# A change to a kernel

A Trainium2 kernel in Tile. Each change is traced through the code before it is run; then its result is given, and at the end why.

## The kernel

This version passes the check below. Parts that the changes do not touch are left out, as marked.

~~~python
from contextlib import ExitStack
import concourse.bass as bass
import concourse.tile as tile
from concourse import mybir
from concourse._compat import with_exitstack
from concourse.masks import make_identity
F32 = mybir.dt.float32
I32 = mybir.dt.int32
BF16 = mybir.dt.bfloat16
AF = mybir.ActivationFunctionType
OP = mybir.AluOpType
AX = mybir.AxisListType
PSUM = bass.MemoryType.PSUM
DRAM = bass.MemoryType.DRAM
P = 128
# ... lines 16 to 19 left out
def kernel_body(
    ctx: ExitStack,
    tc: tile.TileContext,
    x: bass.AP,
    src: bass.AP,
    dst: bass.AP,
    edge_type: bass.AP,
    node_type: bass.AP,
    Wk: bass.AP,
    bk: bass.AP,
    Wq: bass.AP,
    bq: bass.AP,
    Wv: bass.AP,
    bv: bass.AP,
    Wa: bass.AP,
    ba: bass.AP,
    rel_pri: bass.AP,
    rel_att: bass.AP,
    rel_msg: bass.AP,
    skip: bass.AP,
    ln_g: bass.AP,
    ln_b: bass.AP,
    gW: bass.AP,
    att_src: bass.AP,
    att_dst: bass.AP,
    g_bias: bass.AP,
    gamma: bass.AP,
    beta: bass.AP,
    out: bass.AP,
):
    nc = tc.nc
    N, D = x.shape
    E = src.shape[0]
    T = Wk.shape[0]
    R, H = rel_pri.shape
    DK = D // H
    FC = D // P
    BN = P - 2
    NB = -(-N // BN)
    LAST = N - (NB - 1) * BN
    NJ = 7
# ... lines 61 to 68 left out
    assert D == 256 and H == 4 and DK == 64 and R < 7 and N < 8191 - BN
    assert WHOLE + 1 == NJ and NB <= 50 and REST <= 14 * P and NT % G == 0 and TC <= P and SL * SC == EL
    pers = ctx.enter_context(tc.tile_pool(name="pers", bufs=1))
    dram = ctx.enter_context(tc.tile_pool(name="dram", bufs=1, space=DRAM))
    key_d = dram.tile([1, EL + 2], F32, name="key_d")
    dst_d = dram.tile([1, EL + 2], F32, name="dst_d")
    row_d = dram.tile([1, EL], BF16, name="row_d")
    prev_d = dram.tile([1, EL], F32, name="prev_d")
    next_d = dram.tile([1, EL], F32, name="next_d")
    wprev_d = dram.tile([1, NT], F32, name="wprev_d")
    wnext_d = dram.tile([1, NT], F32, name="wnext_d")
    prev0_d = dram.tile([1, EL], F32, name="prev0_d")
# ... lines 81 to 88 stand in the diff
    AV = D + 2
    def dap(t, offset, ap):
        a = t[:, :]
        return bass.AP(tensor=a.tensor, offset=a.offset + offset, ap=ap)
    def bcast(a, n, parts=P):
        return bass.AP(tensor=a.tensor, offset=a.offset, ap=[[0, parts], [1, n]])
    ident = pers.tile([P, P], F32, name="ident")
    make_identity(nc, ident)
    ones = pers.tile([P, P], F32, name="ones")
    nc.vector.memset(ones, 1.0)
    ipart_i = pers.tile([P, 1], I32, name="ipart_i")
    nc.gpsimd.iota(ipart_i, pattern=[[0, 1]], base=0, channel_multiplier=1)
    ipart = pers.tile([P, 1], F32, name="ipart")
    nc.vector.tensor_copy(ipart, ipart_i)
    ifree_i = pers.tile([P, P], I32, name="ifree_i")
    nc.gpsimd.iota(ifree_i, pattern=[[1, P]], base=0, channel_multiplier=0)
    ifree = pers.tile([P, P], F32, name="ifree")
    nc.vector.tensor_copy(ifree, ifree_i)
# ... lines 107 to 109 left out
    same = pers.tile([P, NT], F32, name="same")
    start = pers.tile([P, NT, 2], BF16, name="start")
    blk = pers.tile([1, NT], I32, name="blk")
    idx = pers.tile([P, NT, 2], I32, name="idx")
# ... lines 114 to 118 left out
    def norm_stats(pool, a, tag):
        st = pool.tile([P, nc.vector.BN_STATS_DIM], F32, name="st_" + tag)
        nc.vector.bn_stats(out=st, in_=a)
        mv = pool.tile([P, nc.vector.BN_AGGR_DIM], F32, name="mv_" + tag)
        nc.vector.bn_aggr(out=mv, in_=st)
        rs = pool.tile([P, 1], F32, name="rs_" + tag)
        nc.scalar.activation(rs, mv[:, 1:2], AF.Sqrt, bias=eps_t)
        nc.vector.reciprocal(rs, rs)
        return mv[:, 0:1], rs
    def rows_of(b):
        return LAST if b == NB - 1 else BN
    def load_rows(t, a, b):
        n = rows_of(b)
        nc.sync.dma_start(t[1 : n + 1], a[b * BN : b * BN + n, :])
    def store_rows(a, b, t, eng=None):
        n = rows_of(b)
        (eng or nc.sync).dma_start(a[b * BN : b * BN + n, :], t[1 : n + 1])
    def load_types(pool, b):
        t = pool.tile([P, P], I32, name="ntype")
        n = rows_of(b)
        nc.gpsimd.memset(t, -1)
        nc.sync.dma_start(
            t[:, 1 : n + 1], bass.AP(tensor=node_type.tensor, offset=node_type.offset + b * BN, ap=[[0, P], [1, n]])
        )
        oh = pool.tile([T, P], F32, name="ntype_oh")
        nc.vector.tensor_scalar(oh, t[:T], ipart[:T], None, op0=OP.is_equal)
        return t, oh
    def by_type(pool, psum, a, nt, tag):
        ps = psum.tile([P, FC, P], F32, name="nps")
        for c in range(FC):
            nc.tensor.transpose(ps[:, c, :], a[:, c * P : (c + 1) * P], ident)
        m = pool.tile([P, T, FC, P], F32, name=tag)
        for t in range(T):
            nc.vector.scalar_tensor_tensor(
                m[:, t], nt[:, None, :].to_broadcast([P, FC, P]), float(t), ps, op0=OP.is_equal, op1=OP.mult
            )
        return m
    def linear_rows(ps, m, W, oh, bias):
        for t in range(T):
            for c in range(FC):
                nc.tensor.matmul(ps, m[:, t, c, :], W[:, t, c, :], start=(t == 0 and c == 0), stop=False)
# ... lines 160 to 167 stand in the diff
    C = G
    NC = NT // C
    cont = l0c.tile([P, NC], F32, name="cont")
    target = l0c.tile([P, NC], F32, name="target")
    with ExitStack() as st:
        scores = st.enter_context(tc.tile_pool(name="scorep", bufs=1))
        sbig = st.enter_context(tc.tile_pool(name="sbig", bufs=1))
        swork = st.enter_context(tc.tile_pool(name="swork", bufs=2))
        nconst = st.enter_context(tc.tile_pool(name="nconst", bufs=1))
        nwork = st.enter_context(tc.tile_pool(name="nwork", bufs=2))
        ps_t = st.enter_context(tc.tile_pool(name="ps_t", bufs=1, space=PSUM))
        ps_n = st.enter_context(tc.tile_pool(name="ps_n", bufs=6, space=PSUM))
        W = NJ * P
        RR = 50
        full_rest = REST // P
        def load_edges(a, fill, name):
            t = sbig.tile([P, NJ, P], I32, name=name, tag=name)
            nc.gpsimd.memset(t[:, NJ - 1, :], fill)
            nc.sync.dma_start(
                t[:, :WHOLE, :].rearrange("q j p -> q (j p)"),
                bass.AP(tensor=a.tensor, offset=a.offset, ap=[[WHOLE * P, P], [1, WHOLE * P]]),
            )
            o = a.offset + WHOLE * P * P
            nc.sync.dma_start(
                t[RR : RR + full_rest, NJ - 1, :], bass.AP(tensor=a.tensor, offset=o, ap=[[P, full_rest], [1, P]])
            )
            n = REST - full_rest * P
            if n:
                nc.sync.dma_start(
                    t[RR + full_rest : RR + full_rest + 1, NJ - 1, :n],
                    bass.AP(tensor=a.tensor, offset=o + full_rest * P, ap=[[n, 1], [1, n]]),
                )
            return t
        NONE = 8191
        dst_s = load_edges(dst, NONE, "dst_s")
        typ_s = load_edges(edge_type, 7, "typ_s")
        src_s = load_edges(src, 0, "src_s")
        def load_w(pool, W, name):
            t = pool.tile([P, T, FC, D], F32, name=name)
            for i in range(T):
                nc.scalar.dma_start(t[:, i], W[i].rearrange("(c p) o -> p c o", p=P))
            return t
        def load_b(pool, b, name):
# ... lines 211 to 218 stand in the diff
            rows = slice((h % 2) * DK, (h % 2 + 1) * DK)
            nc.scalar.dma_start(ra_s[rows, h // 2], rel_att[:, h].rearrange("r d e -> d r e"))
            nc.scalar.dma_start(rm_s[rows, h // 2], rel_msg[:, h].rearrange("r d e -> d r e"))
        pri = nconst.tile([P, R, H], F32, name="pri")
        nc.scalar.dma_start(pri.rearrange("p r h -> p (r h)"), bcast(rel_pri, R * H))
        nc.vector.tensor_scalar(pri, pri, 1.0 / float(DK) ** 0.5, None, op0=OP.mult)
        for h in range(H):
            rows = slice((h % 2) * DK, (h % 2 + 1) * DK)
            nc.vector.tensor_tensor(
                ra_s[rows, h // 2], ra_s[rows, h // 2], pri[rows, :, h : h + 1].to_broadcast([DK, R, DK]), op=OP.mult
            )
        ntr_i = sbig.tile([NB, P], I32, name="ntr_i")
        nc.gpsimd.memset(ntr_i, -1)
        nc.sync.dma_start(
            ntr_i[: NB - 1, 1 : BN + 1],
            bass.AP(tensor=node_type.tensor, offset=node_type.offset, ap=[[BN, NB - 1], [1, BN]]),
        )
        nc.sync.dma_start(
            ntr_i[NB - 1 : NB, 1 : LAST + 1],
            bass.AP(tensor=node_type.tensor, offset=node_type.offset + (NB - 1) * BN, ap=[[LAST, 1], [1, LAST]]),
        )
        ntr = sbig.tile([NB, P], F32, name="ntr")
        nc.vector.tensor_copy(ntr, ntr_i)
        nt_c = ps_n.tile([P, NB], F32, name="nps")
        nc.tensor.transpose(nt_c, ntr, ident[:NB, :NB])
        sk = sbig.tile([P, T], F32, name="sk")
        nc.sync.dma_start(sk, bcast(skip, T))
        nc.scalar.activation(sk, sk, AF.Sigmoid)
        nc.vector.memset(alpha, 0.0)
        for t in range(T):
            one = swork.tile([P, NB], F32, name="one")
# ... lines 250 to 294 stand in the diff
            dst_f = sbig.tile([P, NJ, P], F32, name="dst_f", tag="dst_f")
            nc.vector.tensor_copy(dst_f, dst_s)
            past = sbig.tile([P, NB + 1], F32, name="past")
            flat = dst_f.rearrange("q j p -> q (j p)")
            for b in range(NB):
                if b % 2:
                    junk = sort_s[:, 0, :]
                    nc.vector.tensor_scalar(
                        junk, flat, float(b * BN), 0.0, op0=OP.is_ge, op1=OP.add, accum_out=past[:, b : b + 1]
                    )
                else:
                    junk = sort_s[:, 1, :]
                    edge = swork.tile([P, 1], F32, name="edge", bufs=4)
                    nc.gpsimd.memset(edge, 0.5 - b * BN)
                    nc.scalar.activation(junk, flat, AF.Sign, bias=edge, accum_out=past[:, b : b + 1])
            nc.vector.tensor_scalar(past[:, 0:NB:2], past[:, 0:NB:2], float(W), 0.5, op0=OP.add, op1=OP.mult)
            nc.vector.tensor_scalar(past[:, NB:], dst_f[:, NJ - 1, 0:1], 0.0, None, op0=OP.mult)
            num_ps = ps_n.tile([NB, 2], F32, name="nps")
            nc.tensor.matmul(num_ps[:, 0:1], past[:, 0:NB], ones[:, 0:1], start=True, stop=True)
            nc.tensor.matmul(num_ps[:, 1:2], past[:, 1:], ones[:, 0:1], start=True, stop=True)
            num = sbig.tile([NB, 2], F32, name="num")
            nc.vector.tensor_copy(num, num_ps)
            last = sbig.tile([NB, 1], F32, name="last")
            nc.vector.tensor_scalar(last, ipart[:NB], float(NB - 1), float(P * W - E), op0=OP.is_equal, op1=OP.mult)
            nc.vector.tensor_add(num[:, 1:2], num[:, 1:2], last)
            npad = sbig.tile([NB, 1], I32, name="npad")
            nc.vector.tensor_sub(npad, num[:, 0:1], num[:, 1:2])
            nc.vector.tensor_scalar(npad, npad, P - 1, None, op0=OP.bitwise_and)
            nc.vector.tensor_scalar(npad, npad, -1.0, float(P), op0=OP.mult, op1=OP.add)
            nc.vector.tensor_scalar(npad, npad, P - 1, None, op0=OP.bitwise_and)
            npad_f = sbig.tile([NB, 1], F32, name="npad_f")
            nc.vector.tensor_copy(npad_f, npad)
            fill = sbig.tile([NB, 1], F32, name="fill")
            nc.vector.tensor_scalar(fill, ipart[:NB], float(BN), float(BN - 1 - NONE), op0=OP.mult, op1=OP.add)
            inside = sbig.tile([NB, P], F32, name="inside")
            nc.vector.tensor_scalar(inside, ifree[:NB], npad_f, fill, op0=OP.is_lt, op1=OP.mult)
            nc.vector.tensor_scalar(dst_s[:NB, NJ - 1, :], inside, float(NONE), None, op0=OP.add)
            B = [sort_s[:, i, :].rearrange("q (j p) -> q j p", p=P) for i in range(2)]
            A = [sort_s[:, 2, :], sbig.tile([P, W], F32, name="cols1", tag="cols1")]
            word = B[0].bitcast(I32)
# ... lines 335 to 338 left out
            nc.vector.memset(A[1][:, NT:], 1.0)
            place = sbig.tile([P, P], I32, name="place")
            nc.gpsimd.iota(place, pattern=[[1, P]], base=0, channel_multiplier=P)
            gray = sbig.tile([P, P], I32, name="gray")
            nc.vector.tensor_scalar(gray, place, 1, None, op0=OP.logical_shift_right)
            nc.vector.tensor_tensor(gray, gray, place, op=OP.bitwise_xor)
            tile_no = sbig.tile([P, W], I32, name="tile_no", tag="tile_no")
            nc.gpsimd.iota(tile_no, pattern=[[1, W]], base=0, channel_multiplier=0)
            gray_t = sbig.tile([P, W], I32, name="gray_t", tag="gray_t")
            nc.vector.tensor_scalar(gray_t, tile_no, 1, None, op0=OP.logical_shift_right)
            nc.vector.tensor_tensor(gray_t, gray_t, tile_no, op=OP.bitwise_xor)
            def sign(a, bit, shape, name):
                m = swork.tile(shape, I32, name=name, bufs=1)
                nc.vector.tensor_scalar(m, a, bit, 31, op0=OP.logical_shift_right, op1=OP.logical_shift_left)
# ... lines 353 to 375 left out
            def turn(parts):
                ps = ps_t.tile([P, 8 * P], F32, name="turn")
                for j in range(NJ):
                    nc.tensor.transpose(ps[:, j * P : (j + 1) * P], parts(j), ident)
                return ps[:, :W]
            first = swork.tile([P, P], I32, name="sign_r", bufs=1)
            nc.vector.tensor_scalar(first, place, 2, None, op0=OP.bitwise_xor)
            nc.vector.tensor_scalar(first, first, 1, 31, op0=OP.logical_shift_right, op1=OP.logical_shift_left)
            nc.vector.tensor_tensor(word, word, first[:, None, :].to_broadcast([P, NJ, P]), op=OP.bitwise_xor)
            now = 0
            for k in range(1, 8):
                for bit in range(k - 1, -1, -1):
                    in_rows(B[1 - now], B[now], 1 << bit)
                    now = 1 - now
                if k < 7:
                    word = B[now].bitcast(I32)
                    m = sign(gray, k, [P, P], "sign_r")
                    nc.vector.tensor_tensor(word, word, m[:, None, :].to_broadcast([P, NJ, P]), op=OP.bitwise_xor)
                if k in (4, 6):
                    yield
            for k in range(8, 18):
                yield
                ps = turn(lambda j: B[now][:, j, :])
                if k == 17:
                    nc.vector.tensor_scalar(gray_t, tile_no, 512, None, op0=OP.bitwise_xor)
                m = sign(gray_t, k - 8, [P, W], "sign_c")
                nc.vector.tensor_tensor(A[0].bitcast(I32), ps.bitcast(I32), m, op=OP.bitwise_xor)
                now = 0
                for bit in range(k - 8, -1, -1):
                    in_cols(A[1 - now], A[now], 1 << bit)
                    now = 1 - now
                yield
                ps = turn(lambda j: A[now][:, j * P : (j + 1) * P])
                ps = ps.rearrange("q (j s p) -> q j s p", s=2, p=P // 2)
                high = B[1].rearrange("q j (s p) -> q j s p", s=2)[:, :, 1, :]
                nc.vector.tensor_copy(high, ps[:, :, 1, :])
                v = B[0].rearrange("q j (s p) -> q j s p", s=2)
                nc.vector.tensor_tensor(v[:, :, 0, :], ps[:, :, 0, :], high, op=OP.min)
                nc.vector.tensor_tensor(v[:, :, 1, :], ps[:, :, 0, :], high, op=OP.max)
                now = 0
                for bit in range(5, -1, -1):
                    in_rows(B[1 - now], B[now], 1 << bit)
                    now = 1 - now
            def block_of(a, name):
                o = sbig.tile(list(a.shape), I32, name=name, tag="block")
                nc.vector.tensor_scalar(o, a, 1, None, op0=OP.logical_shift_right)
                nc.vector.tensor_scalar(o, o, 4162.0, None, op0=OP.mult)
                nc.vector.tensor_scalar(o, o, 18, None, op0=OP.logical_shift_right)
                nc.vector.tensor_scalar(o, o, float(NB - 1), None, op0=OP.min)
                return o
            def node_in_block(o, d, b, r):
                nc.vector.scalar_tensor_tensor(o, b, -float(BN), d, op0=OP.mult, op1=OP.add)
                far = sbig.tile(list(o.shape), F32, name="far", tag="far")
                nc.vector.tensor_scalar(far, r, 7.0, 1000.0, op0=OP.is_equal, op1=OP.mult)
# ... lines 430 to 433 left out
            ps = turn(lambda j: B[now][:, j, :])
            wr = B[now].rearrange("q j p -> q (j p)").bitcast(I32)
            wc = A[0][:, :NT].bitcast(I32)
            nc.vector.tensor_copy(A[0], ps)
            def field(w, shift, mask, shape, name, tag):
                o = sbig.tile(shape, I32, name=name, tag=tag)
                nc.vector.tensor_scalar(o, w, shift, mask, op0=OP.logical_shift_right, op1=OP.bitwise_and)
                return o
            edge_t = sbig.tile([1, 1], F32, name="edge_t")
# ... lines 443 to 454 left out
            key_i = sbig.tile([P, W], I32, name="key_i", tag="dst_s")
            nc.vector.tensor_scalar(key_i, wr, 13, None, op0=OP.logical_shift_right)
            key_f = sbig.tile([P, W], F32, name="key_f", tag="typ_s")
            nc.vector.tensor_copy(key_f, key_i)
            store(key_d, 1, key_f)
            other = sbig.tile([P, W], F32, name="other", tag="src_s")
            nc.vector.memset(other, 0.0)
            dr = field(wr, 16, NONE, [P, W], "dr", "dst_f")
            drf = sbig.tile([P, W], F32, name="drf", tag="cols1")
            rr = field(wr, 13, 7, [P, W], "rr", "tile_no")
            dlr = sbig.tile([P, W], F32, name="dlr", tag="gray_t")
            far = node_in_block(dlr, dr, block_of(dr, "br"), rr)
            nc.vector.scalar_tensor_tensor(drf, far, 16.0, dr, op0=OP.mult, op1=OP.add)
            store(dst_d, 1, drf)
# ... lines 469 to 475 stand in the diff
                (dst_d, drf, 0, prev_d, wprev_d),
                (dst_d, drf, 2, next_d, wnext_d),
            )):
# ... lines 479 to 485 stand in the diff
                nc.vector.tensor_reduce(whole, other.rearrange("q (j p) -> q j p", p=P), AX.X, OP.min)
                nc.sync.dma_start(dap(wd, 0, [[1, P], [P, NJ - 1]]), whole[:, : NJ - 1])
                nc.sync.dma_start(dap(wd, (NJ - 1) * P, [[1, P // 2], [1, 1]]), whole[: P // 2, NJ - 1 :])
            dc = field(wc, 16, NONE, [P, NT], "dc", "dst_s")
            rc = field(wc, 13, 7, [P, NT], "rc", "tile_no")
            bc = block_of(dc, "bc")
            nc.vector.tensor_copy(blk, bc[0:1])
            nc.vector.memset(same[:, 0:1], 0.0)
            nc.vector.tensor_tensor(same[:, 1:], bc[:, 1:], bc[:, : NT - 1], op=OP.is_equal)
            keyc = sbig.tile([P, NT], F32, name="keyc", tag="src_s")
            nc.vector.scalar_tensor_tensor(keyc, dc, 8.0, rc, op0=OP.mult, op1=OP.add)
            dlf = sbig.tile([P, NT], F32, name="dlf", tag="gray_t")
            node_in_block(dlf, dc, bc, rc)
            nc.vector.tensor_copy(dl, dlf)
            ends_in = sbig.tile([P, 3, NC], F32, name="ends_in")
# ... lines 501 to 503 left out
            ends_ps = ps_n.tile([P, 3, NC], F32, name="nps")
            for i, p in enumerate((0, P - 1, P - 1)):
                nc.tensor.matmul(
                    ends_ps[:, i, :], ident[:, p : p + 1].to_broadcast([P, P]), ends_in[:, i, :], start=True, stop=True
                )
            ends = sbig.tile([P, 3, NC], F32, name="ends")
            nc.vector.tensor_copy(ends, ends_ps)
            nc.vector.memset(cont, 0.0)
            nc.vector.tensor_tensor(cont[:, 1:], ends[:, 0, 1:], ends[:, 1, : NC - 1], op=OP.is_equal)
            nc.vector.tensor_tensor(target, ends[:, 0, :], ends[:, 1, :], op=OP.is_equal)
            nc.vector.tensor_tensor(target, target, cont, op=OP.mult)
            nc.vector.memset(target[:, NC - 1 :], 0.0)
            nc.vector.tensor_scalar(target, target, -1.0, 1.0, op0=OP.mult, op1=OP.add)
            nc.vector.tensor_tensor(target[:, 1:], target[:, 1:], ends[:, 2, : NC - 1], op=OP.mult)
            of_chunk = keyc[:, : NT - C].rearrange("p (c t) -> p c t", t=C)
            nc.vector.tensor_tensor(
                of_chunk, of_chunk, ends[:, 1, : NC - 1, None].to_broadcast([P, NC - 1, C]), op=OP.not_equal
            )
            nc.vector.memset(keyc[:, NT - C :], 1.0)
            nc.vector.tensor_tensor(dl0, keyc, dlf, op=OP.mult)
            nc.vector.tensor_scalar(idx[:, :, 1], wc, NONE, None, op0=OP.bitwise_and)
# ... lines 525 to 540 stand in the diff
        o = a if dtype == BF16 else pool.tile([P, G, P], dtype, name="nbe_oh")
        nc.vector.tensor_scalar(o, a, ipart, None, op0=OP.is_equal)
        return o
    def gather(to, table, index):
        nc.gpsimd.indirect_dma_start(
            out=to, out_offset=None, in_=table[:, :], in_offset=bass.IndirectOffsetOnAxis(ap=index, axis=0)
        )
    with ExitStack() as st:
        GT = 4
        NL, L = 12, 6
        cst = st.enter_context(tc.tile_pool(name="a0k", bufs=1))
        cp = st.enter_context(tc.tile_pool(name="a0c", bufs=1))
# ... lines 553 to 557 left out
        ring = cst.tile([P, NL, L + 1, D], F32, name="ring")
# ... lines 559 to 561 left out
        def gather_more():
            while gathered[0] < NT:
# ... lines 564 to 566 left out
                gather(
                    ring[:, t % NL, slot(t) : slot(t) + 2, :].rearrange("p a d -> p (a d)"), kv_d, idx[:, t, 0:1]
                )
                gathered[0] += 1
        def ordered(ins, mine, others):
            tc.declare_no_dep(ins.ins, group=others, reason="the TensorE reads q before it makes the sums")
            tc.add_to_no_dep_group(mine, ins.ins)
        top_row = cst.tile([P, 1], F32, name="top_row")
        keep = cst.tile([P, 1], F32, name="keep")
        nc.vector.tensor_scalar(top_row, ipart, 0.0, None, op0=OP.is_equal)
# ... lines 577 to 579 left out
        whole = cst.tile([1, 2, H, C], F32, name="whole")
# ... lines 581 to 590 left out
        def chain(c, res):
            keeps = cp.tile([P, 2, P], F32, name="keeps", bufs=2)
            for i, (d, wd) in enumerate(((prev0_d, wprev0_d), (next0_d, wnext0_d))):
# ... lines 594 to 603 left out
            for k in range(0, C, 8):
                t0 = c * C + k
                oh = []
                for i in range(0, 8, GT):
# ... lines 608 to 611 left out
                    oh.append(op.tile([P, GT, P], F32, name="nbe"))
                    nc.vector.tensor_scalar(oh[-1], near, ipart, None, op0=OP.is_equal)
                _, bs = nc.values_load_multi_w_load_instructions(
                    blk[0:1, t0 : t0 + 8],
                    engines=[mybir.EngineType.PE],
                    min_val=0,
                    max_val=NB - 1,
                    skip_runtime_bounds_check_because="blk is at most NB - 1",
# ... lines 620 to 646 left out
            x = pt.tile([P, P], F32, name="turn")
# ... lines 648 to 652 left out
            def scans(a, flags, whole, run, op0, op1, init, late):
                rev = lambda v, back: v[:, ::-1] if back else v
                one = [cp.tile([P, P], F32, name="one%d" % i) for i in range(2)]
# ... lines 656 to 658 left out
                ps = pt.tile([1, 2, H, C], F32, name="turn")
# ... lines 660 to 676 left out
                cps = pt.tile([P, 2], F32, name="turn")
# ... lines 678 to 708 left out
                mps = pt.tile([1, H, C], F32, name="turn")
# ... lines 710 to 726 left out
                dps = pt.tile([1, H, C], F32, name="turn")
# ... lines 728 to 731 left out
            x = pt.tile([P, P], F32, name="turn")
# ... lines 733 to 741 left out
                fps = pt.tile([P, H], F32, name="turn")
# ... lines 743 to 756 left out
        def bulk(c, w, factor):
            wvs, sums = {}, {}
            hot = {}
            def weigh(j):
# ... lines 761 to 766 left out
                for h in range(H):
                    cols = slice(h * DK, (h + 1) * DK)
# ... lines 769 to 783 left out
            if c:
                t = c * C - 1
                _, (at,) = nc.values_load_multi_w_load_instructions(
                    blk[0:1, t : t + 1],
                    engines=[mybir.EngineType.PE, mybir.EngineType.DVE],
                    min_val=0,
                    max_val=NB - 1,
                    skip_runtime_bounds_check_because="blk is at most NB - 1",
                )
                move = wp.tile([P, P], F32, name="move", bufs=1)
                nc.vector.tensor_scalar(
                    move, ifree, target[:, c : c + 1], top_row, op0=OP.is_equal, op1=OP.mult
                )
                a = QA[:, bass.ds(at, 1), :].rearrange("p a d -> p (a d)")
# ... lines 798 to 801 left out
                nc.vector.tensor_tensor(
                    moved[:, :D].rearrange("p (h e) -> p h e", h=H),
                    ps[:, :D].rearrange("p (h e) -> p h e", h=H),
                    factor[:, :, None].to_broadcast([P, H, DK]),
                    op=OP.mult,
                )
                nc.scalar.copy(moved[:, D:], ps[:, D:])
# ... lines 809 to 812 left out
            for j in range(C):
                t = c * C + j
                if j % 8 == 0:
                    _, bs = nc.values_load_multi_w_load_instructions(
                        blk[0:1, t : t + 8],
                        engines=[mybir.EngineType.DVE],
                        min_val=0,
                        max_val=NB - 1,
                        skip_runtime_bounds_check_because="blk is at most NB - 1",
# ... lines 822 to 839 left out
        for _ in chain(0, res):
            pass
        for c in range(NC):
            todo = bulk(c, res["w"], res.get("factor"))
            ahead = chain(c + 1, res) if c + 1 < NC else iter(())
            for k in range(C // 2):
                next(ahead, None)
                if k in (1, 3) or k % 2 and k > 4:
                    next(todo, None)
            for _ in todo:
                next(ahead, None)
            for _ in ahead:
                pass
    acc0 = QA[:, :NB, :]
    adst = pers.tile([P, NB, 3, 2 * H], BF16, name="adst")
    nc.vector.tensor_scalar(has, acc0[:, :, D + 1], 0.0, None, op0=OP.is_gt)
    nc.vector.tensor_scalar(nhas, acc0[:, :, D + 1], 0.0, None, op0=OP.is_equal)
# ... lines 857 to 859 left out
    with ExitStack() as st:
        cst = st.enter_context(tc.tile_pool(name="e0c", bufs=1))
        wk = st.enter_context(tc.tile_pool(name="e0w", bufs=3))
        pp = st.enter_context(tc.tile_pool(name="e0p", bufs=8, space=PSUM))
        wa_s, ba_s = load_w(cst, Wa, "wa_s"), load_b(cst, ba, "ba_s")
        gb_s = cst.tile([T, 2, D], F32, name="gb_s")
        nc.scalar.dma_start(gb_s[:, 0, :], ln_g)
        nc.scalar.dma_start(gb_s[:, 1, :], ln_b)
        gw_s = cst.tile([P, FC, D], F32, name="gw_s")
        nc.scalar.dma_start(gw_s, gW.rearrange("(c p) o -> p c o", p=P))
        asd = cst.tile([P, 2, D], F32, name="asd")
        nc.scalar.dma_start(asd[:, 0, :], bcast(att_src, D))
        nc.scalar.dma_start(asd[:, 1, :], bcast(att_dst, D))
        a_sd = cst.tile([P, NB, 2, H], F32, name="a_sd")
        XB = 4
        xbuf = cst.tile([P, XB, D], F32, name="xbuf")
        hbuf = cst.tile([P, XB, D], F32, name="hbuf")
        nc.gpsimd.memset(xbuf, 0.0)
        nc.gpsimd.memset(hbuf, 0.0)
        def block(b):
            ag = wk.tile([P, D], F32, name="ag")
            xb = xbuf[:, b % XB, :]
# ... lines 882 to 888 stand in the diff
            tr = pp.tile([P, D], F32, name="nps")
            linear_rows(tr, m, wa_s, oh, ba_s)
            gb = pp.tile([P, 2, D], F32, name="nps")
            nc.tensor.matmul(gb, oh, gb_s, start=True, stop=True)
            o = wk.tile([P, D], F32, name="o")
            nc.vector.tensor_scalar(o, hb, nalpha[:, b : b + 1], None, op0=OP.mult)
            nc.vector.scalar_tensor_tensor(o, tr, alpha[:, b : b + 1], o, op0=OP.mult, op1=OP.add)
            mean, rs = norm_stats(wk, o, "o")
            nc.vector.tensor_scalar(o, o, mean, rs, op0=OP.subtract, op1=OP.mult)
            nc.vector.tensor_mul(o, o, gb[:, 0, :])
            nc.vector.tensor_add(o, o, gb[:, 1, :])
            hn = wk.tile([P, D], F32, name="hn")
            nc.scalar.activation(hn, hb, AF.Copy, scale=nhas[:, b : b + 1])
# ... lines 902 to 904 left out
            nc.vector.tensor_add(xn, xb, o)
            mean, rs = norm_stats(wk, xn, "x")
            h2 = wk.tile([P, D], F32, name="h2")
            nc.vector.tensor_scalar(h2, xn, mean, rs, op0=OP.subtract, op1=OP.mult)
            nc.scalar.activation(h2, h2, AF.Relu)
            nc.vector.tensor_add(xn, xn, h2)
            store_rows(r_d, b, xn)
            yield
            hp = pp.tile([P, FC, P], F32, name="nps")
            for c in range(FC):
                nc.tensor.transpose(hp[:, c, :], h2[:, c * P : (c + 1) * P], ident)
            hT = wk.tile([P, FC, P], F32, name="hT")
            nc.scalar.copy(hT, hp)
            wp = pp.tile([P, D], F32, name="nps")
            for c in range(FC):
                nc.tensor.matmul(wp, hT[:, c, :], gw_s[:, c, :], start=(c == 0), stop=(c == FC - 1))
            xw = wk.tile([P, H, XW], F32, name="xw")
            nc.scalar.copy(xw[:, :, :DK], wp.rearrange("p (h e) -> p h e", h=H))
# ... lines 923 to 929 left out
            store_rows(xw_d, b, xw.rearrange("p h e -> p (h e)"))
        parts = []
        for b in range(NB + 3):
            if b < NB:
                parts.append(block(b))
# ... lines 935 to 941 left out
        for i in range(3):
            nc.vector.tensor_copy(adst[:, :, i, :], es)
            if i < 2:
                nc.vector.tensor_tensor(es, es, adst[:, :, i, :], op=OP.subtract)
# ... lines 946 to 951 left out
    with ExitStack() as st:
        GT = 4
        GC = C // GT
        DEEP = 2 * GC + 3
        cst = st.enter_context(tc.tile_pool(name="b1k", bufs=1))
        cp = st.enter_context(tc.tile_pool(name="b1c", bufs=1))
        op = st.enter_context(tc.tile_pool(name="b1o", bufs=2))
        rp = st.enter_context(tc.tile_pool(name="b1r", bufs=DEEP))
# ... lines 960 to 964 left out
        for i, (p, sign) in enumerate(((0, -1.0), (P - 1, 1.0))):
            at = cst.tile([P, 1], F32, name="at%d" % i)
            nc.vector.tensor_scalar(at, ipart, float(p), sign, op0=OP.is_equal, op1=OP.mult)
            nc.vector.tensor_scalar(sel[:, i, :], ones, at, None, op0=OP.mult)
# ... lines 969 to 971 left out
        fp = pt.tile([P, 2, NC], F32, name="turn")
# ... lines 973 to 980 left out
        run = cst.tile([1, 2, H, C], F32, name="run")
        whole = cst.tile([1, 2, H, C], F32, name="whole")
# ... lines 983 to 990 left out
            g = groups[i] = rp.tile([P, GT, H, XW], F32, name="rows")
# ... lines 992 to 1019 left out
        def destination_scores(c):
            ps = pa.tile([P, 2, 512], F32, name="ad")
            half = ps[:, :, : C // 2 * 6 * H].rearrange("p a (t w) -> p a t w", w=6 * H)
            for k, near in enumerate(fetched[c][1]):
                nc.vector.tensor_scalar(near, near, ipart, None, op0=OP.is_equal)
                yield
                for j in range(C // 2):
                    t = c * C + k * C // 2 + j
                    if j % 8 == 0:
                        _, bs = nc.values_load_multi_w_load_instructions(
                            blk[0:1, t : t + 8],
                            engines=[mybir.EngineType.PE],
                            min_val=0,
                            max_val=NB - 1,
                            skip_runtime_bounds_check_because="blk is at most NB - 1",
# ... lines 1035 to 1051 left out
        def chain(c):
# ... lines 1053 to 1062 left out
            x = pt.tile([P, P], F32, name="turn")
# ... lines 1064 to 1068 left out
            one = [cp.tile([P, P], F32, name="one%d" % i) for i in range(2)]
# ... lines 1070 to 1074 left out
            ps = pt.tile([1, 2, H, C], F32, name="turn")
# ... lines 1076 to 1091 left out
            cps = pt.tile([P, 2], F32, name="turn")
# ... lines 1093 to 1108 left out
            x = pt.tile([P, P], F32, name="turn")
# ... lines 1110 to 1119 left out
                ps = pt.tile([P, H], F32, name="turn")
# ... lines 1121 to 1138 left out
        def prepare(i, part):
# ... lines 1140 to 1142 left out
            ex, ends, _ = res[c]
            rows = groups[i]
            mine = slice(g * GT, (g + 1) * GT)
# ... lines 1146 to 1149 left out
            wv, oh = ready[i]
# ... lines 1151 to 1174 left out
        def multiply(t):
            if t % 8 == 0:
                _, bs = nc.values_load_multi_w_load_instructions(
                    blk[0:1, t : t + 8],
                    engines=[mybir.EngineType.DVE],
                    min_val=0,
                    max_val=NB - 1,
                    skip_runtime_bounds_check_because="blk is at most NB - 1",
# ... lines 1183 to 1185 left out
            wv, oh = ready[t // GT]
# ... lines 1187 to 1198 left out
        with tc.manual_schedule():
# ... lines 1200 to 1218 left out
            for c in range(NC):
                ahead = chain(c + 1) if c + 1 < NC else iter(())
# ... lines 1221 to 1243 left out
    with ExitStack() as st:
        cst = st.enter_context(tc.tile_pool(name="e1c", bufs=1))
        wk = st.enter_context(tc.tile_pool(name="e1w", bufs=3))
# ... lines 1247 to 1252 left out
        XB = 4
        xbuf = cst.tile([P, XB, H * XW], F32, name="xbuf")
# ... lines 1255 to 1261 left out
        xbuf = xbuf.rearrange("p x (h e) -> p x h e", h=H)
# ... lines 1263 to 1283 left out
        nc.scalar.activation(mu, sum_ps, AF.Copy, scale=1.0 / N)
# ... lines 1285 to 1294 left out
        nc.scalar.activation(sc, var_ps, AF.Sqrt, bias=eps_t, scale=1.0 / N)
# ... lines 1296 to 1323 left out
def kernel(**inputs):
# ... lines 1325 to 1331 left out
    for name in _INS:
        a = _np.ascontiguousarray(inputs[name])
        arrays[f"in_{name}_dram"] = a
        args.append(nc.dram_tensor(f"in_{name}_dram", a.shape, _mybir.dt.from_np(a.dtype), kind="ExternalInput").ap())
    for i, (shape, dtype) in enumerate(_OUTS):
        dt = _mybir.dt.from_np(_np.dtype(dtype))
        args.append(nc.dram_tensor(f"out_{i}_dram", shape, dt, kind="ExternalOutput").ap())
# ... lines 1339 to 1343 left out
~~~

## The check

Each version is built for the chip and then run in the instruction-level simulator with its race detector on. The run must end, and the outputs must be finite and agree with the reference within bounds. A version can fail by a data race, a semaphore race, a deadlock, NaN or inf, wrong values, a read of memory that it has not written, or a refusal by the build. The simulator fills memory that was never written with NaN and refuses most reads of bytes that still belong to an earlier tile. Tile gives a tile its slot at its first write; tiles of one tag take their slots in the order in which the code first writes them, while other ready work may be reordered; a deadlock over slots is found when the kernel is built.

## Change 1, to the kernel above

~~~diff
--- before.py
+++ after.py
@@ -81,8 +81,10 @@
     next0_d = dram.tile([1, EL], F32, name="next0_d")
     wprev0_d = dram.tile([1, NT], F32, name="wprev0_d")
     wnext0_d = dram.tile([1, NT], F32, name="wnext0_d")
-    kv_d = dram.tile([N * R, 2 * D], F32, name="kv_d")
-    h_d = dram.tile([N, D], F32, name="h_d")
+    kv_d = dram.tile([(N + P) * R, 2 * D], F32, name="kv_d")
+    SB = (N + T * (P - 1)) // P
+    sorted_d = dram.tile([(SB + 1) * P, D + 1], F32, name="sorted_d")
+    hq_d = dram.tile([N + P, 2 * D], F32, name="hq_d")
     r_d = dram.tile([N, D], F32, name="r_d")
     XW = DK + 1
     xw_d = dram.tile([N, H * XW], F32, name="xw_d")
@@ -160,8 +162,7 @@
         nc.tensor.matmul(ps, oh, bias, start=False, stop=True)
     qapool = tc.tile_pool(name="qapool", bufs=1)
     QA = qapool.__enter__().tile([P, NB + 1, AV], F32, name="QA")
-    nc.vector.memset(QA[:, 0, :D], 0.0)
-    nc.vector.memset(QA[:, :, D:], 0.0)
+    nc.gpsimd.memset(QA, 0.0)
     l0p = tc.tile_pool(name="l0p", bufs=1)
     l0c = l0p.__enter__()
     dl0 = l0c.tile([P, NT], BF16, name="dl0")
@@ -211,8 +212,12 @@
             t = pool.tile([T, D], F32, name=name)
             nc.scalar.dma_start(t, b)
             return t
-        wq_s, wk_s, wv_s = load_w(nconst, Wq, "wq_s"), load_w(nconst, Wk, "wk_s"), load_w(nconst, Wv, "wv_s")
-        bk_s, bq_s, bv_s = load_b(nconst, bk, "bk_s"), load_b(nconst, bq, "bq_s"), load_b(nconst, bv, "bv_s")
+        w_s = nconst.tile([P, FC, T, 3, D], F32, name="w_s")
+        b_s = nconst.tile([T, 3, D], F32, name="b_s")
+        for i, (w, b) in enumerate(((Wq, bq), (Wk, bk), (Wv, bv))):
+            for t in range(T):
+                nc.scalar.dma_start(w_s[:, :, t, i, :], w[t].rearrange("(c p) o -> p c o", p=P))
+            nc.scalar.dma_start(b_s[:, i, :], b)
         ra_s = nconst.tile([P, FC, R, DK], F32, name="ra_s")
         rm_s = nconst.tile([P, FC, R, DK], F32, name="rm_s")
         for h in range(H):
@@ -250,45 +255,168 @@
             nc.vector.tensor_scalar(one, nt_c, float(t), None, op0=OP.is_equal)
             nc.vector.scalar_tensor_tensor(alpha, one, sk[:, t : t + 1], alpha, op0=OP.mult, op1=OP.add)
         nc.vector.tensor_scalar(nalpha, alpha, -1.0, 1.0, op0=OP.mult, op1=OP.add)
-        XB = 3
-        xbuf = nconst.tile([P, XB, D], F32, name="xbuf")
-        nc.gpsimd.memset(xbuf, 0.0)
+        NX = -(-N // P)
+        REM = N - (NX - 1) * P
+        typ_i = sbig.tile([NX, P], I32, name="typ_i")
+        nc.gpsimd.memset(typ_i, -1)
+        nc.scalar.dma_start(
+            typ_i[: NX - 1], bass.AP(tensor=node_type.tensor, offset=node_type.offset, ap=[[P, NX - 1], [1, P]])
+        )
+        nc.scalar.dma_start(
+            typ_i[NX - 1 : NX, :REM],
+            bass.AP(tensor=node_type.tensor, offset=node_type.offset + (NX - 1) * P, ap=[[REM, 1], [1, REM]]),
+        )
+        typ_f = sbig.tile([NX, P], F32, name="typ_f")
+        nc.vector.tensor_copy(typ_f, typ_i)
+        typ_ps = ps_n.tile([P, NX], F32, name="nps")
+        nc.tensor.transpose(typ_ps, typ_f, ident[:NX, :NX])
+        of_type = sbig.tile([P, T, NX], F32, name="of_type")
+        for t in range(T):
+            nc.vector.tensor_scalar(of_type[:, t, :], typ_ps, float(t), None, op0=OP.is_equal)
+        upper = sbig.tile([P, P], F32, name="upper")
+        nc.vector.tensor_scalar(upper, ifree, ipart, None, op0=OP.is_ge)
+        many = ps_n.tile([P, 2, T * NX], F32, name="nps")
+        flat_types = of_type.rearrange("p t x -> p (t x)")
+        nc.tensor.matmul(many[:, 0, :], upper, flat_types, start=True, stop=True)
+        nc.tensor.matmul(many[:, 1, :], ones, flat_types, start=True, stop=True)
+        column = sbig.tile([P, T, NX], F32, name="column")
+        nc.vector.tensor_copy(column.rearrange("p t x -> p (t x)"), many[:, 1, :])
+        upto = sbig.tile([P, T, NX], F32, name="upto")
+        for t in range(T):
+            nc.vector.tensor_tensor_scan(upto[:, t, :], ones[:, :NX], column[:, t, :], 0.0, OP.mult, OP.add)
+        count = sbig.tile([P, T], F32, name="count")
+        nc.vector.tensor_copy(count, upto[:, :, NX - 1])
+        nc.vector.tensor_sub(upto, upto, column)
+        nc.vector.tensor_add(upto.rearrange("p t x -> p (t x)"), upto.rearrange("p t x -> p (t x)"), many[:, 0, :])
+        blocks_i = sbig.tile([P, T], I32, name="blocks_i")
+        nc.vector.tensor_copy(blocks_i, count)
+        nc.vector.tensor_scalar(blocks_i, blocks_i, float(P - 1), None, op0=OP.add)
+        nc.vector.tensor_scalar(blocks_i, blocks_i, 7, None, op0=OP.logical_shift_right)
+        stop_at = sbig.tile([P, T], F32, name="stop_at")
+        nc.vector.tensor_copy(stop_at, blocks_i)
+        begin = sbig.tile([P, T], F32, name="begin")
+        nc.vector.memset(begin[:, 0:1], 0.0)
+        for t in range(1, T):
+            nc.vector.tensor_add(stop_at[:, t : t + 1], stop_at[:, t - 1 : t], stop_at[:, t : t + 1])
+        nc.vector.tensor_scalar(begin[:, 1:], stop_at[:, : T - 1], float(P), None, op0=OP.mult)
+        kind_f = sbig.tile([T, SB], F32, name="kind_f")
+        nc.vector.tensor_scalar(kind_f, ifree[:T, :SB], stop_at[:T, 0:1], None, op0=OP.is_ge)
+        for t in range(1, T - 1):
+            nc.vector.scalar_tensor_tensor(
+                kind_f, ifree[:T, :SB], stop_at[:T, t : t + 1], kind_f, op0=OP.is_ge, op1=OP.add
+            )
+        kind_i = sbig.tile([1, SB], I32, name="kind_i")
+        nc.vector.tensor_copy(kind_i, kind_f[0:1])
+        kind_oh = sbig.tile([T, SB], F32, name="kind_oh")
+        nc.vector.tensor_scalar(kind_oh, kind_f, ipart[:T], None, op0=OP.is_equal)
+        place_f = sbig.tile([P, NX], F32, name="place_f")
+        for t in range(T):
+            nc.vector.tensor_scalar(upto[:, t, :], upto[:, t, :], begin[:, t : t + 1], -1.0, op0=OP.add, op1=OP.add)
+        nc.vector.tensor_mul(upto, upto, of_type)
+        nc.vector.tensor_add(place_f, upto[:, 0, :], upto[:, 1, :])
+        for t in range(2, T):
+            nc.vector.tensor_add(place_f, place_f, upto[:, t, :])
+        place_i = sbig.tile([P, NX], I32, name="place_i")
+        nc.vector.tensor_copy(place_i, place_f)
+        edge = sbig.tile([P, T], F32, name="edge")
+        nc.vector.tensor_add(edge, begin, count)
+        fills = sbig.tile([P, T], F32, name="fills")
+        nc.vector.tensor_scalar(fills, stop_at, float(P), ipart, op0=OP.mult, op1=OP.subtract)
+        nc.vector.tensor_scalar(fills, fills, -1.0, None, op0=OP.add)
+        spare = sbig.tile([P, 1], F32, name="spare")
+        nc.vector.tensor_scalar(spare, ipart, float(SB * P), None, op0=OP.add)
+        good = sbig.tile([P, T], F32, name="good")
+        nc.vector.tensor_tensor(good, fills, edge, op=OP.is_ge)
+        nc.vector.tensor_scalar(fills, fills, spare, None, op0=OP.subtract)
+        nc.vector.tensor_mul(fills, fills, good)
+        nc.vector.tensor_scalar(fills, fills, spare, None, op0=OP.add)
+        fills_i = sbig.tile([P, T], I32, name="fills_i")
+        nc.vector.tensor_copy(fills_i, fills)
+        def scatter(table, to, index, key):
+            i = nc.gpsimd.indirect_dma_start(
+                out=table, out_offset=bass.IndirectOffsetOnAxis(ap=index, axis=0), in_=to, in_offset=None
+            )
+            tc.declare_no_dep(i.ins, group=key, reason="each row is written once")
+            tc.add_to_no_dep_group(key, i.ins)
+        no_row = sbig.tile([P, D + 1], F32, name="no_row")
+        nc.gpsimd.memset(no_row, 0.0)
+        nc.vector.tensor_scalar(no_row[:, D:], ipart, float(N), None, op0=OP.add)
+        for b in range(N // P + 1, SB):
+            nc.sync.dma_start(sorted_d[b * P : (b + 1) * P, :], no_row)
+        number = sbig.tile([P, NX], I32, name="number")
+        nc.gpsimd.iota(number, pattern=[[P, NX]], base=0, channel_multiplier=1)
+        for t in range(T):
+            scatter(sorted_d[:, :], no_row, fills_i[:, t : t + 1], "sorted")
+        for j in range(NX):
+            n = P if j < NX - 1 else REM
+            xr = swork.tile([P, D + 1], F32, name="xr", bufs=5)
+            nc.scalar.dma_start(xr[:n, :D], x[j * P : j * P + n, :])
+            nc.scalar.copy(xr[:, D:], number[:, j : j + 1])
+            scatter(sorted_d[:, :], xr[:n, :], place_i[:n, j : j + 1], "sorted")
+        node_no = sbig.tile([P, SB], I32, name="node_no")
+        kinds = {}
         def node_inputs(b):
-            xb = xbuf[:, b % XB, :]
-            load_rows(xb, x, b)
-            nt, oh = load_types(nwork, b)
-            mean, rs = norm_stats(nwork, xb, "n")
-            hb = nwork.tile([P, D], F32, name="hb")
-            nc.vector.tensor_scalar(hb, xb, mean, rs, op0=OP.subtract, op1=OP.mult)
+            xb = nwork.tile([P, D + 1], F32, name="xb")
+            nc.sync.dma_start(xb, sorted_d[b * P : (b + 1) * P, :])
+            nc.scalar.copy(node_no[:, b : b + 1], xb[:, D:])
+            mean, rs = norm_stats(nwork, xb[:, :D], "n")
+            hq = nwork.tile([P, 2, D], F32, name="hq")
+            hb = hq[:, 0, :]
+            nc.vector.tensor_scalar(hb, xb[:, :D], mean, rs, op0=OP.subtract, op1=OP.mult)
             nc.scalar.activation(hb, hb, AF.Relu)
-            store_rows(h_d, b, hb)
-            return by_type(nwork, ps_n, hb, nt, "hm"), oh
-        def node_block(b, m, oh):
-            qp = ps_n.tile([P, D], F32, name="nps")
-            linear_rows(qp, m, wq_s, oh, bq_s)
-            nc.scalar.copy(QA[:, b + 1, :D], qp)
-            n = rows_of(b)
+            ps = ps_n.tile([P, FC, P], F32, name="nps")
+            for c in range(FC):
+                nc.tensor.transpose(ps[:, c, :], hb[:, c * P : (c + 1) * P], ident)
+            hT = nwork.tile([P, FC, P], F32, name="hT")
+            nc.scalar.copy(hT, ps)
+            return hq, hT
+        def node_block(b, hq, hT):
+            if b % 8 == 0:
+                n = min(8, SB - b)
+                _, ks = nc.values_load_multi_w_load_instructions(
+                    kind_i[0:1, b : b + n],
+                    engines=[mybir.EngineType.PE],
+                    min_val=0,
+                    max_val=T - 1,
+                    skip_runtime_bounds_check_because="a block is of one of T types",
+                )
+                kinds.update({b + i: k for i, k in enumerate(ks)})
+            kind = bass.ds(kinds.pop(b), 1)
+            qk = ps_n.tile([P, 2, D], F32, name="nps")
+            v = ps_n.tile([P, D], F32, name="nps")
+            for o, cols in ((qk.rearrange("p i d -> p (i d)"), slice(0, 2)), (v, slice(2, 3))):
+                for c in range(FC):
+                    nc.tensor.matmul(
+                        o, hT[:, c, :], w_s[:, c, kind, cols, :].rearrange("p a i d -> p (a i d)"),
+                        start=(c == 0), stop=False,
+                    )
+                nc.tensor.matmul(
+                    o, kind_oh[:, b : b + 1].to_broadcast([T, P]), b_s[:, cols, :].rearrange("p i d -> p (i d)"),
+                    start=False, stop=True,
+                )
+            nc.scalar.copy(hq[:, 1, :], qk[:, 0, :])
+            scatter(hq_d[:, :], hq.rearrange("p i d -> p (i d)"), node_no[:, b : b + 1], "hq")
+            kv = nwork.tile([P, 2, D], F32, name="kv", bufs=1)
+            nc.scalar.copy(kv[:, 0, :], qk[:, 1, :])
+            nc.vector.tensor_copy(kv[:, 1, :], v)
+            tp = ps_n.tile([P, 2, FC, P], F32, name="nps")
+            for i in range(2):
+                for c in range(FC):
+                    nc.tensor.transpose(tp[:, i, c, :], kv[:, i, c * P : (c + 1) * P], ident)
+            ts = nwork.tile([P, 2, FC, P], F32, name="kvT", bufs=1)
+            nc.scalar.copy(ts, tp)
             rel = nwork.tile([P, R, 2, H, DK], F32, name="rel")
-            for i, (W, bias, A, name) in enumerate(((wk_s, bk_s, ra_s, "k"), (wv_s, bv_s, rm_s, "v"))):
-                tp = ps_n.tile([P, FC, P], F32, name="nps")
-                for o in range(FC):
-                    cols = slice(o * P, (o + 1) * P)
-                    for t in range(T):
-                        for c in range(FC):
-                            nc.tensor.matmul(
-                                tp[:, o, :], W[:, t, c, cols], m[:, t, c, :], start=(t == 0 and c == 0), stop=False
-                            )
-                    nc.tensor.matmul(tp[:, o, :], bias[:, cols], oh, start=False, stop=True)
-                ts = nwork.tile([P, FC, P], F32, name=name + "T")
-                nc.scalar.copy(ts, tp)
+            for i, A in enumerate((ra_s, rm_s)):
                 for h in range(H):
                     rows = slice((h % 2) * DK, (h % 2 + 1) * DK)
                     rp = ps_n.tile([P, R, DK], F32, name="nps")
-                    nc.tensor.matmul(rp, ts[rows, h // 2, :], A[rows, h // 2], start=True, stop=True)
+                    nc.tensor.matmul(rp, ts[rows, i, h // 2, :], A[rows, h // 2], start=True, stop=True)
                     nc.scalar.copy(rel[:, :, i, h, :], rp)
-            nc.sync.dma_start(
-                kv_d[b * BN * R : (b * BN + n) * R, :].rearrange("(n r) d -> n (r d)", r=R),
-                rel[1 : n + 1].rearrange("p r i h e -> p (r i h e)"),
+            scatter(
+                kv_d.rearrange("(n r) d -> n (r d)", r=R),
+                rel.rearrange("p r i h e -> p (r i h e)"),
+                node_no[:, b : b + 1],
+                "kv",
             )
         def sort_edges():
             sort_s = scores.tile([P, 3, W], F32, name="sort_s", tag="scores")
@@ -469,7 +597,7 @@
             dlh = sbig.tile([P, W], BF16, name="dlh")
             nc.vector.tensor_copy(dlh, dlr)
             store(row_d, 0, dlh)
-            begins = sbig.tile([P, 2, W], F32, name="begins")
+            begins = [B[1 - now].rearrange("q j p -> q (j p)"), sbig.tile([P, W], F32, name="begins")]
             for i, (ids, mine, o, d, wd) in enumerate((
                 (key_d, key_f, 0, prev0_d, wprev0_d),
                 (key_d, key_f, 2, next0_d, wnext0_d),
@@ -479,7 +607,7 @@
                 load(other, ids, o)
                 nc.vector.tensor_tensor(other, mine, other, op=OP.is_equal)
                 if o == 0:
-                    nc.vector.tensor_scalar(begins[:, i // 2, :], other, -1.0, 1.0, op0=OP.mult, op1=OP.add)
+                    nc.vector.tensor_scalar(begins[i // 2], other, -1.0, 1.0, op0=OP.mult, op1=OP.add)
                 nc.vector.tensor_scalar(other, other, 1.0, BIG, op0=OP.subtract, op1=OP.mult)
                 store(d, 0, other)
                 whole = sbig.tile([P, NJ], F32, name="whole%d" % i)
@@ -525,16 +653,23 @@
             nc.vector.scalar_tensor_tensor(idx[:, :, 0], idx[:, :, 1], float(R), rc, op0=OP.mult, op1=OP.add)
             for i in range(2):
                 yield
-                ps = turn(lambda j: begins[:, i, j * P : (j + 1) * P])
+                ps = turn(lambda j: begins[i][:, j * P : (j + 1) * P])
                 nc.vector.tensor_copy(start[:, :, i], ps[:, :NT])
         sort = sort_edges()
         ahead = node_inputs(0)
-        for b in range(NB):
+        for b in range(SB):
             next(sort, None)
-            mine, ahead = ahead, node_inputs(b + 1) if b + 1 < NB else None
+            mine, ahead = ahead, node_inputs(b + 1) if b + 1 < SB else None
             node_block(b, *mine)
         for _ in sort:
             pass
+        QG = 7
+        for b in range(0, NB - 1, QG):
+            nc.sync.dma_start(
+                QA[1 : BN + 1, b + 1 : b + QG + 1, :D],
+                hq_d[b * BN : (b + QG) * BN, D:].rearrange("(b p) d -> p b d", p=BN),
+            )
+        nc.sync.dma_start(QA[1 : LAST + 1, NB, :D], hq_d[(NB - 1) * BN : N, D:])
     def node_by_edge(pool, c, dtype=F32):
         a = pool.tile([P, G, P], BF16, name="nbe")
         nc.sync.dma_start(a.rearrange("p g e -> p (g e)"), dap(row_d, c * G * P, [[0, P], [1, G * P]]))
@@ -882,7 +1017,7 @@
             load_rows(xb, x, b)
             nt, oh = load_types(wk, b)
             hb = hbuf[:, b % XB, :]
-            load_rows(hb, h_d, b)
+            load_rows(hb, hq_d[:, :D], b)
             nc.vector.tensor_scalar(ag, acc0[:, b, :D], rnrel[:, b : b + 1], None, op0=OP.mult)
             m = by_type(wk, pp, ag, nt, "tm")
             yield
~~~

### Trace

1. Hunks in order.
- DRAM: `kv_d` gains P·R rows; new `sorted_d` [(SB+1)·P, D+1]; `hq_d` [N+P, 2D] replaces `h_d`.
- `QA`: whole-tile GpSimd memset replaces two partial memsets.
- `w_s` [P,FC,T,3,D] and `b_s` replace six tiles.
- Large hunk: counting sort of nodes by type, scatters into `sorted_d`, new `node_inputs`/`node_block` with register-picked weights, scatters into `hq_d` and `kv_d`, several new `nps` tiles.
- `begins`: slot 0 becomes `B[1 - now]`.
- Loop runs to SB; `QA` is loaded from `hq_d` in groups of 7.
- `block` reads `hq_d[:, :D]`.

2. Sizes. N and T are not printed. `RR = 50` and `NB <= 50` suggest NB = 50, so N is near 6250. Worked with N = 6250 and T = 3: NX = 49, REM = 106, SB = 6631 // 128 = 51, LAST = 76.
The `QA` loop `range(0, 49, 7)` ends at b = 42: columns 43..49, rows up to 49·126 = 6174. The last DMA fills column 50 from rows 6174..6249. This fits when NB−1 is a multiple of 7. Partitions 0 and 127 come from `nc.gpsimd.memset(QA, 0.0)`.

3. PSUM. `ps_t` takes 2 banks and `ps_n` 6. `qk` [P,2,256] fp32 and `tp` [P,2,2,128] are 2 KiB each, one bank. `many` is 2·147·4 = 1176 B. Its two matmuls are each complete groups; the Trainium skill, PSUM — Partial Sum Buffer, says a starting matmul clears bits and leaves data, so `many[:, 0, :]` survives. `qk` and `v` have separate tiles and each group opens with `start=(c == 0)`. The add into `upto` takes one PSUM input, `many[:, 0, :]`.
Can slots run out? In block b the live tiles are the next block's `ps`, `qk`, `v`, `tp`, the `rp` series and, in single blocks, `num_ps` or `ends_ps` of `sort_edges`. Each is released by a copy that needs only earlier-written tiles. `kv` with bufs=1 is freed by the transposes into `tp`, `kvT` by the `rp` matmuls of its own block. No cycle forms.

4. Positions. `upper[p, f] = f >= p`, so `many[:, 0]` is the inclusive count down the partitions of a column. `upto - column` is the count in earlier columns. With `+ begin - 1` and the `of_type` mask, `place_f` is unique per node. `typ_i` is −1 past REM and those partitions are not scattered (`xr[:n]`, `place_i[:n]`).
`blocks_i` = (count+127) >> 7, `stop_at` is its running sum, `begin[t]` = 128·`stop_at[t-1]`. With counts 2100, 2080, 2070: blocks 17, 17, 17, `stop_at` 17, 34, 51, `begin` 0, 2176, 4352. The bound SB holds: the block total is at most (N + 127T) // 128. `kind_f` counts passed boundaries among the first T−1 and stays in 0..T−1.

5. Is every row of `sorted_d` written before `xb` reads it? `fills` = 128·`stop_at` − p − 1 spans the last block of each type; rows at or above `edge` get `no_row`, the rest go to SB·128 + p, unique within one DMA. Type 0: rows 2100..2175 are filled, 76 rows. Unused blocks: the used count is at least ceil(N/128) = 49 = `N // P + 1`, and the loop prefills 49 and 50. For N a multiple of 128 block N/128 could be skipped, but only if every count were a multiple of 128 too. The spare block SB is written T times under the "sorted" group and never read. The prefill is outside the group, so the scatters stay ordered behind it.

6. Do the no-dependency groups open a race? `declare_no_dep(i.ins, group=key)` drops edges only among members. In "sorted" the T fill scatters share spare rows, carrying equal bytes. In "hq" and "kv" padding rows have node number N + p (`no_row[:, D:] = ipart + N`). Padding rows in the last blocks of types 0, 1 and 2 can therefore name the same destination. A fill row at partition q of its block comes from source partition p = 127 − q, so its number is N + 127 − q, unique within one block. Prefilled blocks use N + q, also unique. Across blocks rows among N..N+127 of `hq_d` and `kv_d` are written more than once, so the stated reason is not strictly true. The `QA` loads stop at row N and `load_rows` too; gathers index by `src` < N. How the race detector treats declared pairs is not printed; the values read are unaffected. This stays the open risk.

7. Are source tiles safe under the groups? `xr` (bufs=5), `hq` and `rel` are rewritten by non-members, which wait for release after the scatter reads. `node_no[:, b]` is written by `nc.scalar.copy` before both scatters read it. `hq` is complete: half 0 in `node_inputs`, half 1 from `qk[:, 0, :]`. `xr[:n]` has D columns from `x` and one from `number`, value j·128 + p, exact in fp32.

8. Padding values. A zero row gives mean 0 and variance 0; `bias=eps_t` keeps `rs` finite, so h = 0 and q, k, v equal the bias. Edges padded with `src` 0 and type 7 index row 7 of `kv_d`, inside node 1's written rows.

9. New operands. The register offset `kind` sits on the moving operand `w_s[:, c, kind, cols, :]`, loaded for PE; the slice is contiguous, 512 or 256 columns. The bias matmul uses a broadcast stationary `kind_oh[:, b:b+1]` [T,P] against `b_s` on the same T partitions, selecting the row of that type. Scatters are issued from GpSimd, which the Trainium skill, DMA: Bandwidth & Descriptors, names for indirect DMA, with indices unique per DMA as it requires. After the transposes `ts[rows, i, h // 2, :]` holds features on partitions, matching `A[rows, h // 2]`. The new `edge` is in `sbig`; the one in `sort_edges` is a local in `swork`. `kinds` is loaded at b = 0, 8, …, 48 (n = 3) before each `pop`.

10. Is `B[1 - now]` free? The last `in_rows` loop has six steps from `now = 0`, ending at 0, so `wr` is `B[0]` and `begins[0]` is `B[1]`. `wc` is `A[0]`, `sort_s[:, 2, :]`. The `turn` lambda reads `B[now]` earlier. `B[1]` is written at i = 0 and read in the final `turn`; no printed line touches it in between. The bodies of `load` and `store` are left out.

11. Space. `w_s` equals the three old tiles. Removed per partition: `hm` 2·3 KiB, `xbuf` 3 KiB, `ntype` and `ntype_oh` 2 KiB, half of `begins` 3.5 KiB, `kT`/`vT` 4 KiB. Added: `xr` about 5 KiB, `xb` 2, `hq` 2 more than `hb`, `hT` 2, `kv` and `kvT` 4, small `sbig` tiles about 6. Net growth is a few KiB; the total cannot be formed from the printed lines.

12. Forecast. No printed line gives a fault certain on every schedule. The possible ones rank: repeated writes to discard rows under the groups, then SBUF space. The riskiest new access is the read of `sorted_d` blocks, closed by the `fills_i` scatter and `for b in range(N // P + 1, SB)`. A pass is expected, with moderate confidence.

Verdict before the run: it passes the check (chance of passing: 62 in 100).

### Result

The version failed with a data race.

~~~text
RaceCondition: Single-core race (core 0)
WRITE(sorted_d_72) without proper synchronization with prior op WRITE(sorted_d_72) that updates DMASW4_49 to 16, but this WRITE only waited on DMASW4_49 >= 0. Both are SDMA packets (numbered per (queue, engine) ring, over the whole run, in the order their producers registered them): prior is packet #4 on SWDGE queue 0 (qPoolDynamic) engine 11; current is packet #5 on SWDGE queue 0 (qPoolDynamic) engine 11: same ring (engine 11), but no packet from #4 up to (not including) #5 carries DMB or WB, and a bit on the later packet itself orders nothing before it. Remedy: DMB or WB on the earlier packe [cut]
Prior Instruction I-280 :  PL DMACopy wait:S[DVE_49]>=89 out=[dt.float32@sorted_d_72_set:[[257, 6656], [1, 257]]] in=[dt.float32@no_row_271_set:[[257, 128], [1, 257]], dt.int32@fills_i_269_set:[[3, 128], [1, 1]], R[Pool_last_index_278]] queue=qPoolDynamic mode=Copy oob_is_err=True cce_op=AluOpType.bypass single_packet=False ant_dge_precooked=False  update:S[DMASW4_49]+=16
Current Instruction I-283 :  PL DMACopy out=[dt.float32@sorted_d_72_set:[[257, 6656], [1, 257]]] in=[dt.float32@no_row_271_set:[[257, 128], [1, 257]], dt.int32@fills_i_269_set+1:[[3, 128], [1, 1]], R[Pool_last_index_281]] queue=qPoolDynamic mode=Copy oob_is_err=True cce_op=AluOpType.bypass single_packet=False ant_dge_precooked=False  update:S[DMASW5_49]+=16
~~~

## Trying a fix

Step 6 found it: I-280 and I-283 are the fills for columns 0 and 1 of `fills_i`, writing common spare rows of `sorted_d_72` from `no_row` unordered. The remedy text is cut. The patch makes the destinations distinct, and also the discard numbers for `hq_d` and `kv_d`.

~~~diff
--- before.py
+++ after.py
@@ -82,8 +82,9 @@
     wprev0_d = dram.tile([1, NT], F32, name="wprev0_d")
     wnext0_d = dram.tile([1, NT], F32, name="wnext0_d")
-    kv_d = dram.tile([(N + P) * R, 2 * D], F32, name="kv_d")
     SB = (N + T * (P - 1)) // P
-    sorted_d = dram.tile([(SB + 1) * P, D + 1], F32, name="sorted_d")
-    hq_d = dram.tile([N + P, 2 * D], F32, name="hq_d")
+    PAD = (SB - N // P - 1 + T) * P
+    kv_d = dram.tile([(N + PAD) * R, 2 * D], F32, name="kv_d")
+    sorted_d = dram.tile([(SB + T) * P, D + 1], F32, name="sorted_d")
+    hq_d = dram.tile([N + PAD, 2 * D], F32, name="hq_d")
     r_d = dram.tile([N, D], F32, name="r_d")
     XW = DK + 1
@@ -324,11 +325,12 @@
         nc.vector.tensor_scalar(fills, stop_at, float(P), ipart, op0=OP.mult, op1=OP.subtract)
         nc.vector.tensor_scalar(fills, fills, -1.0, None, op0=OP.add)
-        spare = sbig.tile([P, 1], F32, name="spare")
-        nc.vector.tensor_scalar(spare, ipart, float(SB * P), None, op0=OP.add)
+        spare = sbig.tile([P, T], F32, name="spare")
+        for t in range(T):
+            nc.vector.tensor_scalar(spare[:, t : t + 1], ipart, float((SB + t) * P), None, op0=OP.add)
         good = sbig.tile([P, T], F32, name="good")
         nc.vector.tensor_tensor(good, fills, edge, op=OP.is_ge)
-        nc.vector.tensor_scalar(fills, fills, spare, None, op0=OP.subtract)
+        nc.vector.tensor_sub(fills, fills, spare)
         nc.vector.tensor_mul(fills, fills, good)
-        nc.vector.tensor_scalar(fills, fills, spare, None, op0=OP.add)
+        nc.vector.tensor_add(fills, fills, spare)
         fills_i = sbig.tile([P, T], I32, name="fills_i")
         nc.vector.tensor_copy(fills_i, fills)
@@ -341,10 +343,11 @@
         no_row = sbig.tile([P, D + 1], F32, name="no_row")
         nc.gpsimd.memset(no_row, 0.0)
-        nc.vector.tensor_scalar(no_row[:, D:], ipart, float(N), None, op0=OP.add)
         for b in range(N // P + 1, SB):
+            nc.vector.tensor_scalar(no_row[:, D:], ipart, float(N + (b - N // P - 1) * P), None, op0=OP.add)
             nc.sync.dma_start(sorted_d[b * P : (b + 1) * P, :], no_row)
         number = sbig.tile([P, NX], I32, name="number")
         nc.gpsimd.iota(number, pattern=[[P, NX]], base=0, channel_multiplier=1)
         for t in range(T):
+            nc.vector.tensor_scalar(no_row[:, D:], ipart, float(N + PAD - (T - t) * P), None, op0=OP.add)
             scatter(sorted_d[:, :], no_row, fills_i[:, t : t + 1], "sorted")
         for j in range(NX):
~~~

Each type gets its own 128 spare rows, and each prefilled block and each fill its own 128 discard numbers, so members of the three groups write disjoint rows. All values stay exact in fp32. `no_row` is rewritten between its uses, which Tile orders. SBUF grows by a few bytes, DRAM by some discard rows. Hidden risks remain: how later readers wait for every group member, and the register-offset matmuls, not yet reached by the run. Chance of passing: 70 in 100.

The patched version passed the check.

The run confirms that the fills no longer race, though it tested no hunk alone, and the patched version was not run on a chip. This is a cure: fills, spare rows and discard rows are now disjoint. Rewriting `no_row[:, D:]` before each use also adds order: each rewrite waits until the earlier prefill or fill that reads `no_row` is complete, and the next one waits for the rewrite. That chain alone would order the reported pair, so the run does not show that the separate spare rows were needed for it. No message reported a race on `hq_d` or `kv_d`; the separate discard numbers rest on reading the code. `range(N // P + 1, SB)` still skips block N/128, left unwritten if every type count is a multiple of 128.

## Why change 1 failed

The rule, stated in the Trainium skill, DMA: Bandwidth & Descriptors: sharing a queue or ring does not order the writes of two DMAs; waiting on the first one's completion semaphore does. `declare_no_dep` took that wait away.

Before the change no scatter wrote these tables: each block stored its own row range of `h_d` and `kv_d`.

In the rows that they share, the reported writes put equal bytes, and nothing reads those rows, so there only the checker objects.

The trace in hindsight. Steps 5 and 6 found the pair and let it go. Step 5: "The spare block SB is written T times under the "sorted" group and never read." Step 6: "How the race detector treats declared pairs is not printed; the values read are unaffected." This weighed the pair by the values read. The check lists a data race among the failures and makes no exception for declared pairs or for equal bytes.

Step 12's "No printed line gives a fault certain on every schedule" is false. Partition 127 gives `fills` = 128·`stop_at` − 128, which lies below `edge` on any input. So all T fill scatters write row SB·128 + 127 with no order between them.

Step 8's "inside node 1's written rows" holds only for R ≥ 4, and R is not printed. SB = 51 and T = 3 agree with the message.

To carry over. When scatters are placed in a `declare_no_dep` group, work out each member's destination rows, including spare and padding rows. Unless another dependency or wait orders the two members, a row that both write is an unordered pair of writes and fails the race check even when the bytes are equal and never read.
